# Expert ranks kept per group as int16 by the scalar engine, top-4 mask built from threshold compares, slot lookup moved to the routing steps

A Trainium2 kernel in raw Bass, reviewed for correctness before it was run.

## The reference

~~~python
import numpy as np
import jax
import jax.numpy as jnp
def _softmax(x, axis=-1):
    return jax.nn.softmax(x, axis=axis)
def _gelu(x):
    return jax.nn.gelu(x, approximate=True)
def _silu(x):
    return jax.nn.silu(x)
def _sigmoid(x):
    return jax.nn.sigmoid(x)
def _layernorm(x, axis=-1, eps=1e-05):
    m = jnp.mean(x, axis=axis, keepdims=True)
    v = jnp.var(x, axis=axis, keepdims=True)
    return (x - m) / jnp.sqrt(v + eps)
def _scatter_add(tgt, idx, src, axis=0):
    return tgt.at[idx].add(src)
def _segment_sum(src, seg, n):
    return jax.ops.segment_sum(src, seg, n)
kernel_name = 'mk_prb_d1_jaxref_r8_17d16a'
def setup_inputs(seed: int=0):
    np.random.seed(seed)
    _w = jnp.asarray
    def _L0_attn_setup():
        import jax, jax.numpy as jnp
        import numpy as np
        B, N, H = (2, 512, 256)
        NH, HD = (16, 128)
        BLK = 32
        EPS = 1e-06
        def _lightning_attn(x, slope_rate, w_qkv, w_gate, w_out, norm_w):
            b, n, _ = x.shape
            h, d = (NH, HD)
            nb = n // BLK
            qkv = jax.nn.silu(jnp.einsum('bnf,of->bno', x, w_qkv))
            qkv = qkv.reshape(b, n, h, 3 * d)
            q, k, v = jnp.split(qkv, 3, axis=-1)
            q = q.transpose(0, 2, 1, 3)
            k = k.transpose(0, 2, 1, 3)
            v = v.transpose(0, 2, 1, 3)
            s = slope_rate.astype(jnp.float32)
            arr = jnp.arange(1, BLK + 1, dtype=jnp.float32)
            q_decay = jnp.exp(-s * arr[:, None])
            k_decay = jnp.exp(-s * (BLK - arr)[:, None])
            idx = arr[:, None] - arr[None, :]
            diag_decay = jnp.where(idx >= 0, jnp.exp(-s * idx), 0.0)
            block_decay = jnp.exp(-s * BLK)
            qb = q.reshape(b, h, nb, BLK, d).transpose(2, 0, 1, 3, 4)
            kb = k.reshape(b, h, nb, BLK, d).transpose(2, 0, 1, 3, 4)
            vb = v.reshape(b, h, nb, BLK, d).transpose(2, 0, 1, 3, 4)
            def step(kv, blk):
                qi, ki, vi = blk
                o_inter = jnp.einsum('bhmd,bhde->bhme', qi * q_decay, kv)
                qk = jnp.einsum('bhmd,bhnd->bhmn', qi, ki) * diag_decay
                o_intra = jnp.einsum('bhmn,bhne->bhme', qk, vi)
                kv_new = block_decay * kv + jnp.einsum('bhmd,bhme->bhde', ki * k_decay, vi)
                return (kv_new, o_inter + o_intra)
            kv0 = jnp.zeros((b, h, d, d), dtype=jnp.float32)
            _, out = jax.lax.scan(step, kv0, (qb, kb, vb))
            out = out.transpose(1, 2, 0, 3, 4).reshape(b, h, n, d)
            out = out.transpose(0, 2, 1, 3).reshape(b, n, h * d)
            var = jnp.mean(out * out, axis=-1, keepdims=True)
            out = norm_w * (out * jax.lax.rsqrt(var + EPS))
            gate = jax.nn.sigmoid(jnp.einsum('bnf,of->bno', x, w_gate))
            return jnp.einsum('bno,fo->bnf', gate * out, w_out)
        key = jax.random.key(seed)
        ks = jax.random.split(key, 5)
        scale = 0.02
        x = jax.random.normal(ks[0], (B, N, H), dtype=jnp.float32)
        slopes = (1.0 / 2.0 ** (8.0 * np.arange(1, NH + 1) / NH)).astype(np.float32)
        slope_rate = jnp.asarray(slopes).reshape(NH, 1, 1)
        w_qkv = jax.random.normal(ks[1], (3 * NH * HD, H), dtype=jnp.float32) * scale
        w_gate = jax.random.normal(ks[2], (NH * HD, H), dtype=jnp.float32) * scale
        w_out = jax.random.normal(ks[3], (H, NH * HD), dtype=jnp.float32) * scale
        norm_w = jnp.ones((NH * HD,), dtype=jnp.float32)
        return {'hidden_states': x, 'slope_rate': slope_rate, 'w_qkv': w_qkv, 'w_gate': w_gate, 'w_out': w_out, 'norm_w': norm_w}
    _L0_attn_in = _L0_attn_setup()
    def _L0_ffn_setup():
        import jax, jax.numpy as jnp
        import numpy as np
        B, T, D = (2, 128, 256)
        E, F, K = (64, 64, 4)
        S, HS = (2, 64 * 4)
        key = jax.random.key(seed)
        ks = jax.random.split(key, 9)
        s = 0.02
        f32 = jnp.float32
        return {'x': jax.random.normal(ks[0], (B, T, D), f32), 'router_w': jax.random.normal(ks[1], (D, E), f32) * s, 'router_bias': jnp.zeros((E,), f32), 'wg': jax.random.normal(ks[2], (E, D, F), f32) * s, 'wu': jax.random.normal(ks[3], (E, D, F), f32) * s, 'wd': jax.random.normal(ks[4], (E, F, D), f32) * s, 'swg': jax.random.normal(ks[5], (S, D, HS), f32) * s, 'swu': jax.random.normal(ks[6], (S, D, HS), f32) * s, 'swd': jax.random.normal(ks[7], (S, HS, D), f32) * s}
    _L0_ffn_in = _L0_ffn_setup()
    _d = {'L0_attn_hidden_states': _L0_attn_in['hidden_states'], 'L0_attn_slope_rate': _L0_attn_in['slope_rate'], 'L0_attn_w_qkv': _L0_attn_in['w_qkv'], 'L0_attn_w_gate': _L0_attn_in['w_gate'], 'L0_attn_w_out': _L0_attn_in['w_out'], 'L0_attn_norm_w': _L0_attn_in['norm_w'], 'L0_ffn_router_w': _L0_ffn_in['router_w'], 'L0_ffn_router_bias': _L0_ffn_in['router_bias'], 'L0_ffn_wg': _L0_ffn_in['wg'], 'L0_ffn_wu': _L0_ffn_in['wu'], 'L0_ffn_wd': _L0_ffn_in['wd'], 'L0_ffn_swg': _L0_ffn_in['swg'], 'L0_ffn_swu': _L0_ffn_in['swu'], 'L0_ffn_swd': _L0_ffn_in['swd']}
    _x0 = _d['L0_attn_hidden_states']
    _d['L0_attn_hidden_states'] = jax.random.normal(jax.random.fold_in(jax.random.key(seed), 1), (2, 2048, 256), dtype=_x0.dtype)
    del _x0
    return _d
def reference(L0_attn_hidden_states, L0_attn_slope_rate, L0_attn_w_qkv, L0_attn_w_gate, L0_attn_w_out, L0_attn_norm_w, L0_ffn_router_w, L0_ffn_router_bias, L0_ffn_wg, L0_ffn_wu, L0_ffn_wd, L0_ffn_swg, L0_ffn_swu, L0_ffn_swd):
    def _L0_attn_ref(hidden_states, slope_rate, w_qkv, w_gate, w_out, norm_w):
        import jax, jax.numpy as jnp
        import numpy as np
        B, N, H = (2, 512, 256)
        NH, HD = (16, 128)
        BLK = 32
        EPS = 1e-06
        def _lightning_attn(x, slope_rate, w_qkv, w_gate, w_out, norm_w):
            b, n, _ = x.shape
            h, d = (NH, HD)
            nb = n // BLK
            qkv = jax.nn.silu(jnp.einsum('bnf,of->bno', x, w_qkv))
            qkv = qkv.reshape(b, n, h, 3 * d)
            q, k, v = jnp.split(qkv, 3, axis=-1)
            q = q.transpose(0, 2, 1, 3)
            k = k.transpose(0, 2, 1, 3)
            v = v.transpose(0, 2, 1, 3)
            s = slope_rate.astype(jnp.float32)
            arr = jnp.arange(1, BLK + 1, dtype=jnp.float32)
            q_decay = jnp.exp(-s * arr[:, None])
            k_decay = jnp.exp(-s * (BLK - arr)[:, None])
            idx = arr[:, None] - arr[None, :]
            diag_decay = jnp.where(idx >= 0, jnp.exp(-s * idx), 0.0)
            block_decay = jnp.exp(-s * BLK)
            qb = q.reshape(b, h, nb, BLK, d).transpose(2, 0, 1, 3, 4)
            kb = k.reshape(b, h, nb, BLK, d).transpose(2, 0, 1, 3, 4)
            vb = v.reshape(b, h, nb, BLK, d).transpose(2, 0, 1, 3, 4)
            def step(kv, blk):
                qi, ki, vi = blk
                o_inter = jnp.einsum('bhmd,bhde->bhme', qi * q_decay, kv)
                qk = jnp.einsum('bhmd,bhnd->bhmn', qi, ki) * diag_decay
                o_intra = jnp.einsum('bhmn,bhne->bhme', qk, vi)
                kv_new = block_decay * kv + jnp.einsum('bhmd,bhme->bhde', ki * k_decay, vi)
                return (kv_new, o_inter + o_intra)
            kv0 = jnp.zeros((b, h, d, d), dtype=jnp.float32)
            _, out = jax.lax.scan(step, kv0, (qb, kb, vb))
            out = out.transpose(1, 2, 0, 3, 4).reshape(b, h, n, d)
            out = out.transpose(0, 2, 1, 3).reshape(b, n, h * d)
            var = jnp.mean(out * out, axis=-1, keepdims=True)
            out = norm_w * (out * jax.lax.rsqrt(var + EPS))
            gate = jax.nn.sigmoid(jnp.einsum('bnf,of->bno', x, w_gate))
            return jnp.einsum('bno,fo->bnf', gate * out, w_out)
        return _lightning_attn(hidden_states, slope_rate, w_qkv, w_gate, w_out, norm_w)
    def _L0_ffn_ref(x, router_w, router_bias, wg, wu, wd, swg, swu, swd):
        import jax, jax.numpy as jnp
        import numpy as np
        B, T, D = (2, 128, 256)
        E, F, K = (64, 64, 4)
        S, HS = (2, 64 * 4)
        b, t, d = x.shape
        flat = x.reshape(b * t, d)
        n = flat.shape[0]
        logits = flat @ router_w
        scores = jax.nn.softmax(logits, axis=-1)
        _, topk_idx = jax.lax.top_k(logits + router_bias, K)
        topk_scores = jnp.take_along_axis(scores, topk_idx, axis=-1)
        topk_scores = topk_scores / topk_scores.sum(axis=-1, keepdims=True)
        comb = jnp.zeros((n, E), dtype=flat.dtype).at[jnp.arange(n)[:, None], topk_idx].set(topk_scores)
        g = jax.nn.silu(jnp.einsum('nd,edf->nef', flat, wg))
        u = jnp.einsum('nd,edf->nef', flat, wu)
        routed = jnp.einsum('ne,nef,efd->nd', comb, g * u, wd)
        sg = jax.nn.silu(jnp.einsum('nd,sdh->nsh', flat, swg))
        su = jnp.einsum('nd,sdh->nsh', flat, swu)
        shared = jnp.einsum('nsh,shd->nd', sg * su, swd)
        return (routed + shared).reshape(b, t, d)
    x = L0_attn_hidden_states
    xn = _layernorm(x, axis=-1)
    x = x + _L0_attn_ref(xn, L0_attn_slope_rate, L0_attn_w_qkv, L0_attn_w_gate, L0_attn_w_out, L0_attn_norm_w) + _L0_ffn_ref(xn, L0_ffn_router_w, L0_ffn_router_bias, L0_ffn_wg, L0_ffn_wu, L0_ffn_wd, L0_ffn_swg, L0_ffn_swu, L0_ffn_swd)
    return x
_drawn_inputs = setup_inputs
def setup_inputs(seed=0):
    import zlib
    import numpy as np
    out = dict(_drawn_inputs(seed))
    spreads = {'L0_attn_norm_w': (1.0, 0.6), 'L0_ffn_router_bias': (0.0, 0.8)}
    factors = {'L0_ffn_router_w': 8.0,
     'L0_ffn_wg': 8.0,
     'L0_ffn_wu': 8.0,
     'L0_ffn_wd': 8.0,
     'L0_attn_w_gate': 11.097,
     'L0_ffn_swg': 8.0,
     'L0_ffn_swu': 8.0,
     'L0_ffn_swd': 8.0}
    for name, (base, spread) in spreads.items():
        noise = np.random.default_rng([zlib.crc32(name.encode()), seed]).standard_normal(out[name].shape)
        drawn = base * np.exp(spread * noise) if base else spread * noise
        out[name] = jnp.asarray(drawn.astype(out[name].dtype))
    for name, factor in factors.items():
        out[name] = (out[name] * factor).astype(out[name].dtype)
    return out
~~~

## The kernel before

This version passed the check below.

Parts that the change does not touch are left out, as marked.

~~~python
from contextlib import ExitStack
import concourse.bass as bass
from concourse import mybir
F32 = mybir.dt.float32
F32R = mybir.dt.float32r
BF16 = mybir.dt.bfloat16
I32 = mybir.dt.int32
U32 = mybir.dt.uint32
ALU = mybir.AluOpType
ACT = mybir.ActivationFunctionType
AX = mybir.AxisListType
P = 128
B, N, D = 2, 2048, 256
T = B * N
KD = D // P
NH, HD = 16, 128
SB = 512
NSB = T // SB
CH = SB // P
SB_PER_SEQ = N // SB
NT = T // P
E, F, TOPK = 64, 64, 4
SLOT_TILES = T * TOPK // P + E
S, HS = 2, 256
FT = S * HS // P
LN_EPS = 1e-5
RMS_EPS = 1e-6
NSTEP = NH * NSB
SW = 2 * KD * 512 + FT * D
RING = 3
NPAIR = SLOT_TILES // 2
WE = KD * 2 * F
assert 2 * F == P
SHARED_COLS = (slice(0, 2 * KD * 512), slice(2 * KD * 512, SW))
GU = ((4, 5), (0, 1))
LINKS = 9
WC = KD * 4 * P
TAB = 2 * P + 2
SLOTS = NSTEP + 3
ROUTE0 = 1
EXPERT0 = ROUTE0 + 3 * NSB + 2
EXPERT1 = EXPERT0 + NPAIR // 2
FIRST_OUT = NSTEP - NSB
COMBINE = [s for s in range(EXPERT1 + 1, FIRST_OUT) if s % NSB != 4][:NT]
assert len(COMBINE) == NT
HEAD_BEFORE_ROWS = {2: 2, 5: 3, 7: 4}
TB = 32
BLK = P // TB
def updates_before(i, c):
    return (SB_PER_SEQ * CH - 1) * (i // SB_PER_SEQ) + CH * (i % SB_PER_SEQ) + c
def lightning_moe(nc, x, slope, wqkv, wgate, wout, norm_w, router_w, router_bias,
                  wexp, wdown, swg, swu, swd, out):
    xn_dram = nc.dram_tensor("xn_rows", [T, D], F32, kind="Internal").ap()
    slot_x = nc.dram_tensor("slot_x", [SLOT_TILES * P, D], F32, kind="Internal").ap()
    slot_y = nc.dram_tensor("slot_y", [SLOT_TILES * P, D], F32, kind="Internal").ap()
    tab_dram = nc.dram_tensor("decay_tables", [NH, P, TAB], F32, kind="Internal").ap()
    part = nc.dram_tensor("part", [T, D], F32, kind="Internal").ap()
    xz_dram = nc.dram_tensor("rows_turned", [2, P, BLK, 4 * TB], F32, kind="Internal").ap()
    part2 = nc.dram_tensor("part2", [T, D], F32, kind="Internal").ap()
    top = ExitStack()
    with top:
        def sem(name):
            return top.enter_context(nc.semaphore(name))
        def sb_in(stack):
            return lambda name, shape, dt=F32: stack.enter_context(nc.sbuf_tensor(name, shape, dt))
        bank = [top.enter_context(nc.psum_tensor(f"bank{i}", [P, 512], F32)) for i in range(8)]
# ... lines 67 to 72 left out
        wgt = keep("wgt", [P, NT, TOPK])
        etab = keep("etab", [1, 2 * P], I32)
        raw = keep("raw", [P, WC + D + 1 + TAB])
        rms = keep("rms", [P, NT])
        rmsv = keep("rmsv", [P, NT])
        mhalf = keep("mhalf", [P, CH])
        with ExitStack() as st:
            sb = sb_in(st)
            res = [sb(f"res{i}", [P, CH, D]) for i in range(2)]
        xs = [keep(f"xs{i}", [P, 2, D]) for i in range(2)]
        with ExitStack() as st:
            sb = sb_in(st)
            prod = sb("prod", [P, CH * TOPK, E])
            oh = sb("oh", [P, CH * TOPK, E], BF16)
            idxf = sb("idxf", [P, NT * TOPK])
            rank = sb("rank", [P, NT * TOPK])
            posf = sb("posf", [P, CH * TOPK])
            iota_e = sb("iota_e", [P, E])
            base2 = sb("base2", [P, E])
            pk = sb("pk", [P, NT, TOPK])
            ps4 = sb("ps4", [P, NT])
            pi4 = sb("pi4", [P, NT])
            ecl = sb("ecl", [P, 2])
        we = [keep(f"we{i}", [P, 2, WE]) for i in range(2)]
        wd = [keep(f"wd{i}", [P, D]) for i in range(2)]
        sg = keep("sg", [P, 2 * P])
        hT = keep("hT", [P, P])
        ys = [keep(f"ys{i}", [P, 2, D]) for i in range(2)]
        with ExitStack() as st:
            lc = sb_in(st)("lc", [P, NT, E])
        with ExitStack() as st:
            sb = sb_in(st)
            xz = sb("xz", [P, BLK, 2 * KD, TB])
            xsT = [sb(f"xsT{i}", [P, BLK, 2 * KD, TB]) for i in range(2)]
        yk = [keep(f"yk{i}", [P, TOPK, D]) for i in range(2)]
        xr = [keep(f"xr{i}", [P, D]) for i in range(2)]
        with ExitStack() as st:
            sb = sb_in(st)
            sraw = sb("sraw", [P, SW])
            dm = sb("dm", [P, P])
            swh = sb("swh", [P, SW], F32R)
            swl = sb("swl", [P, SW], F32R)
            xf = sb("xf", [P, KD, SB])
            tab = sb("tab", [P, NH, TAB])
            xin = [sb(f"xin{i}", [P, CH, D]) for i in range(RING)]
            xn = sb("xn", [P, CH, D])
            warm = sb("warm", [P, 1])
            zeros = sb("zeros", [P, 2 * D])
            rw = sb("rw", [P, KD, E])
            rbias = sb("rbias", [P, E])
            stat = sb("stat", [P, CH, 6])
            mv = sb("mv", [P, CH, 2])
            ve = sb("ve", [P, CH])
            rs = sb("rs", [P, CH])
            upper = sb("upper", [P, P], BF16)
            ones_bf = sb("ones_bf", [P, P], BF16)
            lgb = sb("lgb", [P, CH, E])
            m8 = sb("m8", [P, CH, 8])
            i8 = sb("i8", [P, CH, 8], U32)
            mx = sb("mx", [P, CH])
            mask = sb("mask", [P, CH, E], BF16)
            mgrp = sb("mgrp", [P, E])
            macc = sb("macc", [P, E], BF16)
            tot_a = sb("tot_a", [P, E], I32)
            tot_s = sb("tot_s", [P, E], I32)
            cnt = sb("cnt", [P, E])
            incl = sb("incl", [P, E])
            base = sb("base", [P, E])
            zero_e = sb("zero_e", [P, E])
            tcol = sb("tcol", [P, 2])
            le = sb("le", [P, 2, E])
            ecol = sb("ecol", [P, 2])
            slope_b = sb("slope_b", [P, NH])
            ns_all = sb("ns_all", [P, NH])
            dm0 = sb("dm0", [P, P])
            mrow = sb("mrow", [P, P])
            kcol = sb("kcol", [P, NH])
# ... lines 150 to 196 left out
        xl_ready = sem("xl_ready")
        logits_mm = sem("logits_mm")
        route = sem("route")
        lc_ready = sem("lc_ready")
        tab_stored = sem("tab_stored")
        slope_loaded = sem("slope_loaded")
        counted = sem("counted")
        base_step = sem("base_step")
        side_step = sem("side_step")
        pos_ready = sem("pos_ready")
        pk_ready = sem("pk_ready")
        pk_exp = sem("pk_exp")
        wgt_ready = sem("wgt_ready")
        mask_ready = sem("mask_ready")
        rank_mm = sem("rank_mm")
        macc_ready = sem("macc_ready")
        tot_mm = sem("tot_mm")
        etab_mm = sem("etab_mm")
        ecl_ready = sem("ecl_ready")
        routed = sem("routed")
        swh_ready = sem("swh_ready")
        swl_ready = sem("swl_ready")
        sgu_mm = sem("sgu_mm")
        ssg_ready = sem("ssg_ready")
        sh_ready = sem("sh_ready")
        shh_ready = sem("shh_ready")
        shl_ready = sem("shl_ready")
        down_mm = sem("down_mm")
        part_ready = sem("part_ready")
        part_stored = sem("part_stored")
        raw_loaded = sem("raw_loaded")
# ... lines 228 to 280 left out
        xn_grp = xn_dram.rearrange("(g c p) d -> g p c d", c=CH, p=P)
        part_grp = part.rearrange("(g c p) d -> g p c d", c=CH, p=P)
        part2_grp = part2.rearrange("(g c p) d -> g p c d", c=CH, p=P)
        xn_tile = xn_dram.rearrange("(t p) d -> t p d", p=P)
        part_tile = part.rearrange("(t p) d -> t p d", p=P)
        part2_tile = part2.rearrange("(t p) d -> t p d", p=P)
        out_grp = out.rearrange("(g c p) d -> g p c d", c=CH, p=P)
        slot_x_pair = slot_x.rearrange("(t c p) d -> t p c d", c=2, p=P)
        slot_y_pair = slot_y.rearrange("(t c p) d -> t p c d", c=2, p=P)
        zero_parts = slot_x.rearrange("(q p n r) d -> q p n (r d)", q=NSB, p=P, r=2)
        ch = [slice(c * P, (c + 1) * P) for c in range(CH)]
        def at(ap, i):
            rest = " ".join("abc"[1:len(ap.shape) - 1])
            return ap[bass.ds(i, 1)].rearrange(f"o a {rest} -> (o a) {rest}")
        xz_back = xz_dram.rearrange("s (a i) b m -> s b i a m", i=TB)
        def tok(b):
            return slice(b * SB, (b + 1) * SB)
        def chunks(ap):
            return ap.rearrange("p (c m) -> p c m", c=CH)
        def per_chunk(ap):
            return ap.unsqueeze(1).to_broadcast([P, CH, ap.shape[-1]])
        def first_phase_stored(eng):
            eng.wait_ge(part_stored, 16 * NSB)
            eng.wait_ge(xn_stored, 16 * NSB)
            eng.wait_ge(slots_zero, 16 * NSB)
            eng.wait_ge(tab_stored, 16)
        block = top.enter_context(nc.Block())
        @block.sync
        def _(sp):
            sp.dma_start(slope_b[:], slope.partition_broadcast(P)).then_inc(slope_loaded, 16)
            sp.dma_start(xin[0][:], x_grp[0]).then_inc(x_loaded[0], 16)
# ... lines 312 to 375 left out
            for r in range(CH):
                sp.wait_ge(scattered[r], 16 * TOPK * NT // CH)
            for q in range(2):
                load_rows(q)
# ... lines 380 to 420 left out
        def _(pool):
# ... lines 422 to 425 left out
            pool.iota(mrow[:], [[1, P]], base=1, channel_multiplier=0, **exact).then_inc(pool_step, 1)
            pool.iota(kcol[:], [[0, NH]], base=P - 1, channel_multiplier=-1, **exact).then_inc(pool_step, 1)
            pool.iota(iota_e[:], [[1, E]], base=0, channel_multiplier=0, **exact).then_inc(pool_step, 1)
            pool.iota(tcol[:], [[P, 2]], base=0, channel_multiplier=1, **exact).then_inc(pool_step, 1)
            pool.wait_ge(pool_step, 7)
            pool.affine_select(out=ident[:], in_=ident[:], pattern=[[-1, P]], compare_op=ALU.not_equal, fill=1.0,
# ... lines 432 to 438 left out
            def normalise(g):
# ... lines 440 to 444 left out
                for c in range(CH):
                    pool.tensor_scalar(xn[:, c, :], xin[g % RING][:, c, :], mv[:, c, 0:1], rs[:, c:c + 1],
                                       ALU.subtract, ALU.mult).then_inc(xn_ready, 1)
            deviations(0)
            pool.wait_ge(tables, 2)
# ... lines 450 to 453 left out
            for q in range(NSB):
                pool.wait_ge(pos_ready, q + 1)
                pool.nop(nofuse=True)
                for r in range(CH):
                    pool.wait_ge(row_loaded[r], 16 * (q + 1))
                    for k in range(TOPK):
                        pool.indirect_dma_start(out=slot_x, out_offset=bass.IndirectOffsetOnAxis(pos[:, q * CH + r, k:k + 1], 0),
                                                in_=xs[r // 2][:, r % 2, :], in_offset=None).then_inc(scattered[r], 16)
            for q in range(NPAIR):
                pool.wait_ge(xz_ready, q + 1)
# ... lines 464 to 473 left out
            for t in range(NT):
# ... lines 475 to 477 left out
                for k in range(TOPK):
                    pool.indirect_dma_start(out=yk[r][:, k, :], out_offset=None, in_=slot_y,
                                            in_offset=bass.IndirectOffsetOnAxis(pos[:, t, k:k + 1], 0)).then_inc(gathered[r], 16)
            for b in range(NSB):
                pool.wait_ge(rmsv_ready, b + 1)
                pool.tensor_tensor(rms[:, b * CH:(b + 1) * CH], rmsv[:, b * CH:(b + 1) * CH], mhalf[:], ALU.pow).then_inc(rms_ready, 1)
        @block.scalar
        def _(act):
            def rows_T(g):
# ... lines 487 to 489 left out
                for k in range(KD):
                    act.copy(xh[:, k, tok(g)], bank[k][:]).then_inc(xh_ready, 1)
                for k in range(KD):
                    act.copy(xf[:, k, :], bank[k][:]).then_inc(xf_ready, 1)
            act.wait_ge(dve_const, 3)
            act.activation(tab[:, :, P:2 * P], tab[:, :, P:2 * P], ACT.Exp).then_inc(tables, 1)
            act.activation(tab[:, :, 2 * P], karg[:], ACT.Exp).then_inc(tab_ready, 1)
            act.activation(tab[:, :, 2 * P + 1], ns_all[:], ACT.Exp, scale=float(P)).then_inc(tab_ready, 1)
            def split_shared(i):
                part_cols = SHARED_COLS[i]
                act.wait_ge((sraw_loaded, sdown_loaded)[i], (64, 16)[i])
                act.copy(swh[:, part_cols], sraw[:, part_cols]).then_inc(swh_ready, 1)
            split_shared(0)
            rows_T(0)
# ... lines 504 to 506 left out
            def group(g, more):
# ... lines 508 to 512 left out
                def high(ft):
                    act.wait_ge(sh_ready, g * FT + ft + 1)
                    if ft == 0:
                        act.wait_ge(down_mm, 2 * g)
                    act.copy(shh[:, ft, :], sh[ft % 2]).then_inc(shh_ready, 1)
                act.activation(warm[:], ones[:], ACT.Silu)
                gate(0)
                high(0)
                gate(1)
                high(1)
                act.dma_start(at(zero_parts, g), zeros[:].unsqueeze(1).to_broadcast([P, SLOT_TILES // 2 // NSB, 2 * D])).then_inc(slots_zero, 16)
                gate(2)
                high(2)
                gate(3)
                high(3)
                if more:
                    rows_T(g + 1)
            act.wait_ge(dve_const, 5)
            for g in range(NSB - 1):
                group(g, True)
            def split_high_in(h):
                act.wait_ge(raw_loaded, 80 * (h + 1))
                act.copy(wh[h % 2][:, 0:WC], raw[:, 0:WC]).then_inc(wh_ready, 1)
            def split_high_out(h):
                act.wait_ge(wos_ready, h + 1)
                act.copy(wh[h % 2][:, WC:WC + D], wos[:]).then_inc(wh_ready, 1)
            split_high_in(0)
            split_high_out(0)
            group(NSB - 1, False)
            def silu_kv(i, half):
                act.wait_ge((k_mm, v_mm)[half], i + 1)
                if half == 0 and i >= 2:
                    act.wait_ge(kp_ready, i - 1)
                    act.wait_ge(o_mm, i - 1)
                act.activation(kv[i % 2][:, 2 * half:2 * half + 2, :].rearrange("p c n -> p (c n)"), bank[half][:],
                               ACT.Silu).then_inc((k_silu, v_silu)[half], 1)
            def silu_q(i):
                act.wait_ge(q_mm, i + 1)
# ... lines 551 to 557 left out
            def copy_kT(i):
                act.wait_ge(kT_mm, i + 1)
                act.copy(kT[:], bank[2][:]).then_inc(kT_ready, 1)
            def square_o(j):
                act.wait_ge(o_mm, j + 1)
                act.wait_ge(ssq_added, j)
                act.activation(o2[:], bank[4][:], ACT.Square).then_inc(o2_ready, 1)
            def high_og(j):
                act.wait_ge(og_ready, j + 1)
                act.wait_ge(out_mm, KD * j)
                act.copy(ogh[:], og[:]).then_inc(ogh_ready, 1)
            def silu_pair(q):
                act.wait_ge(gu_mm, q + 1)
                act.activation(sg[F:2 * F, :], bank[7][0:F, 0:2 * P], ACT.Silu).then_inc(sg_ready, 1)
            def result(q):
                act.wait_ge(y_mm, q + 1)
                act.wait_ge(y_stored[q % 2], 16 * (q // 2))
                for j in range(2):
                    ins = act.copy(ys[q % 2][:, j, :], bank[6 + j][:, 0:D])
                ins.then_inc(ys_ready, 1)
            for s in range(NSTEP + 1):
                experts = EXPERT0 <= s < EXPERT1
# ... lines 580 to 612 left out
        def _(dve):
# ... lines 614 to 618 left out
            dve.wait_ge(pool_step, 7)
            dve.tensor_scalar(ns_all[:], slope_b[:], -1.0, None, ALU.mult).then_inc(route, 1)
            dve.tensor_scalar(dm0[:], dm[:], 0.0, None, ALU.max).then_inc(dve_const, 1)
            dve.wait_ge(route, 1)
            dve.tensor_tensor(karg[:], kcol[:], ns_all[:], ALU.mult).then_inc(dve_const, 1)
            NCONST = 1
            def decay_args(cols_, row):
# ... lines 626 to 628 left out
            def statistics(g, q, u):
# ... lines 630 to 637 left out
                dve.wait_ge(aggr_done, CH * (g + 1))
                dve.tensor_scalar(ve[:], mv[:, :, 1], LN_EPS, None, ALU.add).then_inc(var_ready, 1)
            def rows_low(g):
                dve.wait_ge(xf_ready, KD * (g + 1))
# ... lines 642 to 652 left out
            for c in range(CH):
                dve.tensor_scalar(xn[:, c, :], xin[0][:, c, :], mv[:, c, 0:1], rs[:, c:c + 1],
                                  ALU.subtract, ALU.mult).then_inc(xn_ready, 1)
            shared_rest(0)
            dve.wait_ge(dve_const, 3)
# ... lines 658 to 662 left out
            def group(g, q, u, more):
                n = [0]
                def link(ins):
                    n[0] += 1
                    ins.then_inc(route, 1)
                    dve.wait_ge(route, NCONST + g * LINKS + n[0])
                def shared(ft):
                    j = g * FT + ft
                    dve.wait_ge(ssg_ready, j + 1)
                    if ft >= 2:
                        dve.wait_ge(shl_ready, j - 1)
                    dve.tensor_tensor(sh[ft % 2], ssg[ft % 2], bank[GU[ft % 2][1]][:], ALU.mult).then_inc(sh_ready, 1)
                def shared_low(ft):
                    j = g * FT + ft
# ... lines 677 to 680 left out
                link(dve.tensor_reduce(mx[:], lg, AX.X, ALU.max))
                dve.tensor_tensor(lc[:, bass.ds(g * CH, CH), :], lg, mx[:].unsqueeze(2).to_broadcast([P, CH, E]), ALU.subtract).then_inc(lc_ready, 1)
                link(dve.tensor_tensor(lgb[:], lg, per_chunk(rbias[:]), ALU.add))
                dve.nop(nofuse=True)
                for c in range(CH):
                    ins = dve.max(m8[:, c, :], lgb[:, c, :])
                    link(ins) if c == CH - 1 else None
                dve.nop(nofuse=True)
                for c in range(CH):
                    ins = dve.max_index(i8[:, c, :], m8[:, c, :], lgb[:, c, :])
                    link(ins) if c == CH - 1 else None
                idx = idxf[:, bass.ds(g * CH * TOPK, CH * TOPK)]
                link(dve.tensor_copy(idx.rearrange("p (c k) -> p c k", c=CH), i8[:, :, 0:TOPK]))
                shared(0)
                if more:
                    statistics(g + 1, q + (u + 1) // RING, (u + 1) % RING)
                shared(1)
                link(dve.tensor_tensor(oh[:], iota_e[:].unsqueeze(1).to_broadcast([P, CH * TOPK, E]),
                                       idx.unsqueeze(2).to_broadcast([P, CH * TOPK, E]), ALU.is_equal))
                shared_low(0)
                shared_low(1)
                shared(2)
                dve.nop(nofuse=True)
                with nc.allow_low_precision(reason="counts below 256 are exact"):
                    dve.tensor_reduce(mask[:], oh[:].rearrange("p (c k) e -> p c e k", k=TOPK), AX.X, ALU.add).then_inc(mask_ready, 1)
                shared_low(2)
                shared(3)
                shared_low(3)
                dve.wait_ge(rank_mm, g + 1)
                rk = bank[3][:, 0:CH * E].rearrange("p (c e) -> p c e", c=CH)
                oh4 = oh[:].rearrange("p (c k) e -> p c k e", k=TOPK)
                prod4 = prod[:].rearrange("p (c k) e -> p c k e", k=TOPK)
                link(dve.tensor_tensor(prod4, oh4, rk.unsqueeze(2).to_broadcast([P, CH, TOPK, E]), ALU.mult))
                dve.nop(nofuse=True)
                link(dve.tensor_reduce(rank[:, bass.ds(g * CH * TOPK, CH * TOPK)], prod[:], AX.X, ALU.add))
                link(dve.tensor_reduce(mgrp[:], mask[:].rearrange("p c e -> p e c"), AX.X, ALU.add))
                dve.tensor_tensor(macc[:], macc[:], mgrp[:], ALU.add).then_inc(macc_ready, 1)
                assert n[0] == LINKS, n
                if more:
                    rows_low(g + 1)
                dve.wait_ge(part_stored, 16 * g)
                for c in range(CH):
                    dve.wait_ge(down_mm, 2 * g + c // 2 + 1)
                    half = (c % 2) * D
                    dve.tensor_tensor(res4[:, c, :], xin[u][:, c, :], bank[6 + c // 2][:, half:half + D],
                                      ALU.add).then_inc(part_ready, 1)
            def scale_out(h):
                dve.wait_ge(raw_loaded, 80 * (h + 1))
                dve.tensor_scalar(wos[:], raw[:, WC:WC + D], raw[:, WC + D:WC + D + 1], 0.5,
                                  ALU.mult, ALU.mult).then_inc(wos_ready, 1)
            def split_low_in(h):
                dve.wait_ge(wh_ready, 2 * (h + 1))
# ... lines 733 to 742 left out
            done = [0]
            def link(ins):
                done[0] += 1
                ins.then_inc(base_step, 1)
                dve.wait_ge(base_step, done[0])
            def count_slots():
                dve.wait_ge(tot_mm, 1)
                dve.tensor_scalar(tot_a[:], bank[3][:, CH * E:CH * E + E], float(P - 1), None, ALU.add).then_inc(counted, 1)
                dve.wait_ge(counted, 1)
                link(dve.tensor_single_scalar(tot_s[:], tot_a[:], P.bit_length() - 1, ALU.logical_shift_right))
# ... lines 753 to 757 left out
                    link(dve.tensor_scalar(le[:, j, :], incl[:], tcol[:, j:j + 1], None, ALU.is_le))
                link(dve.tensor_reduce(ecol[:], le[:], AX.X, ALU.add))
                dve.tensor_scalar(ecl[:], ecol[:], float(E - 1), None, ALU.min).then_inc(ecl_ready, 1)
            routing_ops = [0]
            def side(ins):
                routing_ops[0] += 1
                ins.then_inc(side_step, 1)
                return routing_ops[0]
            def choose(values):
                return side(dve.tensor_tensor(prod[:].rearrange("p (c k) e -> p c k e", k=TOPK),
                                              oh[:].rearrange("p (c k) e -> p c k e", k=TOPK), values, ALU.mult))
            def route_first(q):
                idx = idxf[:, q * CH * TOPK:(q + 1) * CH * TOPK]
                n = side(dve.tensor_tensor(oh[:], iota_e[:].unsqueeze(1).to_broadcast([P, CH * TOPK, E]),
                                           idx.unsqueeze(2).to_broadcast([P, CH * TOPK, E]), ALU.is_equal))
                dve.wait_ge(side_step, n)
                choose(base2[:].unsqueeze(1).unsqueeze(1).to_broadcast([P, CH, TOPK, E]))
            def route_second(q):
                dve.wait_ge(side_step, routing_ops[0])
                n = side(dve.tensor_reduce(posf[:], prod[:], AX.X, ALU.add))
                dve.wait_ge(side_step, n)
                dve.tensor_tensor(pos[:, q * CH:(q + 1) * CH, :].rearrange("p t k -> p (t k)"), posf[:],
                                  rank[:, q * CH * TOPK:(q + 1) * CH * TOPK], ALU.add).then_inc(pos_ready, 1)
                choose(lc[:, q * CH:(q + 1) * CH, :].unsqueeze(2).to_broadcast([P, CH, TOPK, E]))
            def route_third(q):
                dve.wait_ge(side_step, routing_ops[0])
                dve.tensor_reduce(pk[:, q * CH:(q + 1) * CH, :].rearrange("p c k -> p (c k)"), prod[:], AX.X, ALU.add).then_inc(pk_ready, 1)
            def weights():
                dve.wait_ge(pk_exp, 1)
                n = side(dve.tensor_reduce(ps4[:], pk[:], AX.X, ALU.add))
                dve.wait_ge(side_step, n)
                n = side(dve.reciprocal(pi4[:], ps4[:]))
                dve.wait_ge(side_step, n)
                dve.tensor_tensor(wgt[:], pk[:], pi4[:].unsqueeze(2).to_broadcast([P, NT, TOPK]), ALU.mult).then_inc(wgt_ready, 1)
            def routing(s):
                if s == 0:
                    count_slots()
                elif s < ROUTE0 + 3 * NSB:
# ... lines 796 to 809 left out
            def combine(t):
# ... lines 811 to 814 left out
                for k in range(TOPK):
                    dve.wait_ge(summed, TOPK * t + k)
                    dve.scalar_tensor_tensor(xr[r][:], yk[r][:, k, :], wgt[:, t, k:k + 1], xr[r][:],
                                             ALU.mult, ALU.add).then_inc(summed, 1)
            def add_squares(d):
                dve.wait_ge(o2_ready, d + 1)
# ... lines 821 to 823 left out
                else:
                    dve.wait_ge(ssq_added, d - NSB + 1)
                    dve.tensor_tensor(q, q, o2[:], ALU.add).then_inc(ssq_added, 1)
            def decay_scores(j):
                dve.wait_ge(s_mm, j + 1)
                dve.tensor_tensor(chunks(sm[:]), chunks(bank[2][:]), per_chunk(hc[j // NSB % 2][:, 0:P]),
                                  ALU.mult).then_inc(sm_ready, 1)
            def update_state(j):
                bd = hc[j // NSB % 2][:, 2 * P + 1:2 * P + 2]
                first, last = j % SB_PER_SEQ == 0, j % SB_PER_SEQ == SB_PER_SEQ - 1
                dve.wait_ge(kv_mm, j + 1)
                for c in range(CH - 1 if last else CH):
                    new = state[j % 2][:, c + 1, :] if c < CH - 1 else state[(j + 1) % 2][:, 0, :]
                    add = bank[3][:, ch[c]]
                    if first and c == 0:
                        dve.tensor_copy(new, add).then_inc(state_step, 1)
                    else:
                        dve.wait_ge(state_step, updates_before(j, c))
                        dve.scalar_tensor_tensor(new, state[j % 2][:, c, :], bd, add, ALU.mult, ALU.add).then_inc(state_step, 1)
            def decay_keys(i):
                dve.wait_ge(w_ready, i // NSB + 1)
                dve.wait_ge(v_silu, i + 1)
                dve.tensor_scalar(chunks(kp[:]), kv[i % 2][:, :, 0:HD], hc[i // NSB % 2][:, 2 * P:2 * P + 1], None,
                                  ALU.mult).then_inc(kp_ready, 1)
            def decay_queries(i):
                dve.wait_ge(q_silu, i + 1)
                dve.tensor_tensor(chunks(qp[i % 2][:]), chunks(qT[:]), per_chunk(hc[i // NSB % 2][:, P:2 * P]),
                                  ALU.mult).then_inc(qp_ready, 1)
            def gate_o(j):
                dve.wait_ge(tanh_done, j + 1)
                dve.wait_ge(o2_ready, j + 1)
                dve.scalar_tensor_tensor(og[:], tg[:], 1.0, bank[4][:], ALU.add, ALU.mult).then_inc(og_ready, 1)
            def low_og(j):
                dve.wait_ge(ogh_ready, j + 1)
                dve.tensor_tensor(ogl[:], og[:], ogh[:].bitcast(F32), ALU.subtract).then_inc(ogl_ready, 1)
            def add_out(d, k):
# ... lines 860 to 863 left out
                else:
                    dve.wait_ge(acc_added, KD * (d - NSB) + k + 1)
                    dve.tensor_tensor(a, a, bank[5][:], ALU.add).then_inc(acc_added, 1)
            def turn_rows(q):
                dve.wait_ge(pair_rows_loaded[q % 2], 16 * (q // 2 + 1))
                dve.wait_ge(xz_stored, 16 * q)
                dve.transpose(xz[:], xs[q % 2][:].rearrange("p t (k b i) -> p b (t k) i", b=BLK, i=TB)).then_inc(xz_ready, 1)
            def gated(q):
                dve.wait_ge(sg_ready, q + 1)
                for j in range(2):
                    dve.tensor_tensor(hT[j * F:(j + 1) * F, :], sg[F:2 * F, j * P:(j + 1) * P],
                                      bank[7][F:2 * F, j * P:(j + 1) * P], ALU.mult).then_inc(hT_ready, 1)
            def mean_squares(b):
                dve.wait_ge(rms_mm, b + 1)
                dve.tensor_scalar(rmsv[:, b * CH:(b + 1) * CH], bank[6][:, 0:CH], 1.0 / (NH * HD), RMS_EPS,
                                  ALU.mult, ALU.add).then_inc(rmsv_ready, 1)
            def last_sum(b):
                dve.wait_ge(accT_mm, b + 1)
                dve.wait_ge(rms_ready, b + 1)
                dve.wait_ge(res_loaded[b % 2], 16 * (b // 2 + 1))
                for c in range(CH):
                    o = res[b % 2][:, c, :]
                    src = bank[6 + c // 2][:, (c % 2) * D:(c % 2 + 1) * D]
                    dve.scalar_tensor_tensor(o, src, rms[:, b * CH + c:b * CH + c + 1], o, ALU.mult, ALU.add).then_inc(final, 1)
            for s in range(SLOTS):
                experts = EXPERT0 <= s < EXPERT1
# ... lines 890 to 935 left out
        def _(pe):
# ... lines 937 to 948 left out
            def group(g, more):
                pe.wait_ge(xf_ready, KD * (g + 1))
                pe.wait_ge(mask_ready, g)
                for c in range(CH):
                    for k in range(KD):
# ... lines 954 to 958 left out
                for ft in range(FT):
                    j = g * FT + ft
                    if ft >= 2:
                        pe.wait_ge(sh_ready, j - 1)
                    elif ft == 1:
                        pe.wait_ge(sh_ready, FT * g)
                    for i in range(2):
                        dst = bank[GU[ft % 2][i]][:]
                        for k in range(KD):
                            c0 = (i * KD + k) * 512 + ft * P
                            lh, ll = swh[:, c0:c0 + P], swl[:, c0:c0 + P]
                            pe.matmul(dst, lh, xh[:, k, tok(g)], start=(k == 0), stop=False)
                            pe.matmul(dst, lh, xl[:, k, tok(g)], start=False, stop=False)
                            mm = pe.matmul(dst, ll, xh[:, k, tok(g)], start=False, stop=(k == KD - 1))
                    mm.then_inc(sgu_mm, 1)
                pe.wait_ge(mask_ready, g + 1)
                pe.wait_ge(macc_ready, g + 1)
                for c in range(CH):
                    o = bank[3][:, c * E:(c + 1) * E]
                    pe.matmul(o, upper[:], mask[:, c, :], start=True, stop=False)
                    for j in range(c):
                        pe.matmul(o, ones_bf[:], mask[:, j, :], start=False, stop=False)
                    mm = pe.matmul(o, ones_bf[:], macc[:], start=False, stop=True)
                mm.then_inc(rank_mm, 1)
                def down(c, fts):
                    dst = bank[6 + c // 2][:, (c % 2) * D:(c % 2 + 1) * D]
                    for ft in fts:
                        c0 = 2 * KD * 512 + ft * D
                        rh, rl = swh[:, c0:c0 + D], swl[:, c0:c0 + D]
                        lh, ll = shh[:, ft, c * P:(c + 1) * P], shl[:, ft, c * P:(c + 1) * P]
                        pe.matmul(dst, lh, rh, start=(ft == 0), stop=False)
                        pe.matmul(dst, lh, rl, start=False, stop=False)
                        mm = pe.matmul(dst, ll, rh, start=False, stop=(ft == FT - 1))
# ... lines 992 to 1006 left out
            def project(dst, h, which, b):
# ... lines 1008 to 1014 left out
                return mm
            def project_kv(i, half):
                h, b = divmod(i, NSB)
                if half == 0:
# ... lines 1019 to 1023 left out
                for c in range(2 * half, 2 * half + 2):
                    dst = bank[half][:, (c % 2) * 2 * HD:(c % 2 + 1) * 2 * HD]
                    t = slice(b * SB + c * P, b * SB + (c + 1) * P)
                    for k in range(KD):
# ... lines 1028 to 1032 left out
                        mm = pe.matmul(dst, ll, rh, start=False, stop=(k == KD - 1))
                mm.then_inc((k_mm, v_mm)[half], 1)
            def project_q(i):
                pe.wait_ge(k_silu, i + 1)
# ... lines 1037 to 1040 left out
            def turn_keys(i):
                pe.wait_ge(sm_ready, i)
                pe.wait_ge(mask_ready, NSB)
                for c in range(CH):
                    mm = pe.transpose(bank[2][:, ch[c]], kv[i % 2][:, c, 0:HD], ident[:])
                mm.then_inc(kT_mm, 1)
            def scores(j):
                pe.wait_ge(q_silu, j + 1)
                pe.wait_ge(kT_ready, j + 1)
                for c in range(CH):
                    mm = pe.matmul(bank[2][:, ch[c]], kT[:, ch[c]], qT[:, ch[c]], start=True, stop=True)
                mm.then_inc(s_mm, 1)
            def keys_values(j):
                pe.wait_ge(kp_ready, j + 1)
                pe.wait_ge(counted, 1)
                pe.wait_ge(state_step, updates_before(j, 0))
                for c in range(CH - 1 if j % SB_PER_SEQ == SB_PER_SEQ - 1 else CH):
                    mm = pe.matmul(bank[3][:, ch[c]], kp[:, ch[c]], kv[j % 2][:, c, HD:2 * HD], start=True, stop=True)
                mm.then_inc(kv_mm, 1)
            def attend(j):
                pe.wait_ge(sm_ready, j + 1)
                pe.wait_ge(qp_ready, j + 1)
                pe.wait_ge(og_ready, j)
                for c in range(CH):
                    empty = j % SB_PER_SEQ == 0 and c == 0
                    mm = pe.matmul(bank[4][:, ch[c]], kv[j % 2][:, c, HD:2 * HD], sm[:, ch[c]], start=True, stop=empty)
                    if not empty:
                        pe.wait_ge(state_step, updates_before(j, c))
                        mm = pe.matmul(bank[4][:, ch[c]], state[j % 2][:, c, :], qp[j % 2][:, ch[c]], start=False, stop=True)
                mm.then_inc(o_mm, 1)
            def project_out(d, f):
# ... lines 1072 to 1077 left out
                pe.matmul(bank[5][:], lh, ogl[:], start=False, stop=False)
                pe.matmul(bank[5][:], ll, ogh[:], start=False, stop=True).then_inc(out_mm, 1)
            def gate_up(q):
                pe.wait_ge(routed, 1)
# ... lines 1082 to 1095 left out
            def total_counts():
                pe.wait_ge(macc_ready, NSB + 1)
                pe.matmul(bank[3][:, CH * E:CH * E + E], ones_bf[:], macc[:], start=True, stop=True).then_inc(tot_mm, 1)
            def expert_table():
                pe.wait_ge(ecl_ready, 1)
# ... lines 1101 to 1160 left out
def kernel(**inputs):
# ... lines 1162 to 1186 left out
    args = [nc.dram_tensor(k, v.shape, mybir.dt.from_np(v.dtype), kind="ExternalInput").ap() for k, v in arrays.items()]
    args.append(nc.dram_tensor("out_rows", (T, D), F32, kind="ExternalOutput").ap())
# ... lines 1189 to 1192 left out
~~~

## The change

The change takes work off the vector engine in the first phase. The top-4 mask now comes straight from the biased logits, the fourth maximum and the fourth index, so the one-hot matrix is no longer built in each group. The scalar engine copies each group's rank matrix out of PSUM into int16 storage that shares space with later buffers. The routing steps add the expert base to those ranks and pick the slot with the one-hot product they already form.

~~~diff
--- before.py
+++ after.py
@@ -4,8 +4,9 @@
 F32 = mybir.dt.float32
 F32R = mybir.dt.float32r
 BF16 = mybir.dt.bfloat16
 I32 = mybir.dt.int32
+I16 = mybir.dt.int16
 U32 = mybir.dt.uint32
 ALU = mybir.AluOpType
 ACT = mybir.ActivationFunctionType
 AX = mybir.AxisListType
@@ -32,9 +33,9 @@
 WE = KD * 2 * F
 assert 2 * F == P
 SHARED_COLS = (slice(0, 2 * KD * 512), slice(2 * KD * 512, SW))
 GU = ((4, 5), (0, 1))
-LINKS = 9
+LINKS = 8
 WC = KD * 4 * P
 TAB = 2 * P + 2
 SLOTS = NSTEP + 3
 ROUTE0 = 1
@@ -84,23 +85,26 @@
             sb = sb_in(st)
             prod = sb("prod", [P, CH * TOPK, E])
             oh = sb("oh", [P, CH * TOPK, E], BF16)
             idxf = sb("idxf", [P, NT * TOPK])
-            rank = sb("rank", [P, NT * TOPK])
             posf = sb("posf", [P, CH * TOPK])
             iota_e = sb("iota_e", [P, E])
             base2 = sb("base2", [P, E])
             pk = sb("pk", [P, NT, TOPK])
             ps4 = sb("ps4", [P, NT])
             pi4 = sb("pi4", [P, NT])
             ecl = sb("ecl", [P, 2])
+            slot_of = sb("slot_of", [P, CH, E])
+            rank_a = sb("rank_a", [P, NT // 2, E], I16)
         we = [keep(f"we{i}", [P, 2, WE]) for i in range(2)]
         wd = [keep(f"wd{i}", [P, D]) for i in range(2)]
         sg = keep("sg", [P, 2 * P])
         hT = keep("hT", [P, P])
         ys = [keep(f"ys{i}", [P, 2, D]) for i in range(2)]
         with ExitStack() as st:
-            lc = sb_in(st)("lc", [P, NT, E])
+            sb = sb_in(st)
+            lc = sb("lc", [P, NT, E])
+            rank_b = sb("rank_b", [P, NT // 2, E], I16)
         with ExitStack() as st:
             sb = sb_in(st)
             xz = sb("xz", [P, BLK, 2 * KD, TB])
             xsT = [sb(f"xsT{i}", [P, BLK, 2 * KD, TB]) for i in range(2)]
@@ -130,8 +134,10 @@
             m8 = sb("m8", [P, CH, 8])
             i8 = sb("i8", [P, CH, 8], U32)
             mx = sb("mx", [P, CH])
             mask = sb("mask", [P, CH, E], BF16)
+            upto = sb("upto", [P, CH, E])
+            level = sb("level", [P, CH, E])
             mgrp = sb("mgrp", [P, E])
             macc = sb("macc", [P, E], BF16)
             tot_a = sb("tot_a", [P, E], I32)
             tot_s = sb("tot_s", [P, E], I32)
@@ -208,8 +214,9 @@
         pk_exp = sem("pk_exp")
         wgt_ready = sem("wgt_ready")
         mask_ready = sem("mask_ready")
         rank_mm = sem("rank_mm")
+        rank_kept = sem("rank_kept")
         macc_ready = sem("macc_ready")
         tot_mm = sem("tot_mm")
         etab_mm = sem("etab_mm")
         ecl_ready = sem("ecl_ready")
@@ -292,8 +299,11 @@
         def at(ap, i):
             rest = " ".join("abc"[1:len(ap.shape) - 1])
             return ap[bass.ds(i, 1)].rearrange(f"o a {rest} -> (o a) {rest}")
         xz_back = xz_dram.rearrange("s (a i) b m -> s b i a m", i=TB)
+        def rank_rows(g):
+            half = NSB // 2
+            return (rank_a, rank_b)[g // half][:, (g % half) * CH:(g % half + 1) * CH, :]
         def tok(b):
             return slice(b * SB, (b + 1) * SB)
         def chunks(ap):
             return ap.rearrange("p (c m) -> p c m", c=CH)
@@ -524,8 +534,10 @@
                 gate(2)
                 high(2)
                 gate(3)
                 high(3)
+                act.wait_ge(rank_mm, g + 1)
+                act.copy(rank_rows(g), bank[3][:, 0:CH * E].rearrange("p (c e) -> p c e", c=CH)).then_inc(rank_kept, 1)
                 if more:
                     rows_T(g + 1)
             act.wait_ge(dve_const, 5)
             for g in range(NSB - 1):
@@ -694,27 +706,29 @@
                 shared(0)
                 if more:
                     statistics(g + 1, q + (u + 1) // RING, (u + 1) % RING)
                 shared(1)
-                link(dve.tensor_tensor(oh[:], iota_e[:].unsqueeze(1).to_broadcast([P, CH * TOPK, E]),
-                                       idx.unsqueeze(2).to_broadcast([P, CH * TOPK, E]), ALU.is_equal))
+                last = idx.rearrange("p (c k) -> p c k", c=CH)[:, :, TOPK - 1:TOPK]
+                link(dve.tensor_tensor(upto[:], per_chunk(iota_e[:]), last.to_broadcast([P, CH, E]), ALU.is_le))
+                dve.nop(nofuse=True)
+                for c in range(CH):
+                    ins = dve.scalar_tensor_tensor(level[:, c, :], lgb[:, c, :], m8[:, c, TOPK - 1:TOPK], upto[:, c, :],
+                                                   ALU.is_ge, ALU.mult)
+                    link(ins) if c == CH - 1 else None
+                dve.nop(nofuse=True)
+                for c in range(CH):
+                    ins = dve.scalar_tensor_tensor(mask[:, c, :], lgb[:, c, :], m8[:, c, TOPK - 1:TOPK], level[:, c, :],
+                                                   ALU.is_gt, ALU.max)
+                ins.then_inc(mask_ready, 1)
+                dve.wait_ge(mask_ready, g + 1)
+                link(dve.tensor_reduce(mgrp[:], mask[:].rearrange("p c e -> p e c"), AX.X, ALU.add))
                 shared_low(0)
                 shared_low(1)
                 shared(2)
-                dve.nop(nofuse=True)
-                with nc.allow_low_precision(reason="counts below 256 are exact"):
-                    dve.tensor_reduce(mask[:], oh[:].rearrange("p (c k) e -> p c e k", k=TOPK), AX.X, ALU.add).then_inc(mask_ready, 1)
                 shared_low(2)
                 shared(3)
                 shared_low(3)
                 dve.wait_ge(rank_mm, g + 1)
-                rk = bank[3][:, 0:CH * E].rearrange("p (c e) -> p c e", c=CH)
-                oh4 = oh[:].rearrange("p (c k) e -> p c k e", k=TOPK)
-                prod4 = prod[:].rearrange("p (c k) e -> p c k e", k=TOPK)
-                link(dve.tensor_tensor(prod4, oh4, rk.unsqueeze(2).to_broadcast([P, CH, TOPK, E]), ALU.mult))
-                dve.nop(nofuse=True)
-                link(dve.tensor_reduce(rank[:, bass.ds(g * CH * TOPK, CH * TOPK)], prod[:], AX.X, ALU.add))
-                link(dve.tensor_reduce(mgrp[:], mask[:].rearrange("p c e -> p e c"), AX.X, ALU.add))
                 dve.tensor_tensor(macc[:], macc[:], mgrp[:], ALU.add).then_inc(macc_ready, 1)
                 assert n[0] == LINKS, n
                 if more:
                     rows_low(g + 1)
@@ -769,16 +783,18 @@
             def route_first(q):
                 idx = idxf[:, q * CH * TOPK:(q + 1) * CH * TOPK]
                 n = side(dve.tensor_tensor(oh[:], iota_e[:].unsqueeze(1).to_broadcast([P, CH * TOPK, E]),
                                            idx.unsqueeze(2).to_broadcast([P, CH * TOPK, E]), ALU.is_equal))
+                if q == 0:
+                    dve.wait_ge(rank_kept, NSB)
+                n = side(dve.tensor_tensor(slot_of[:], rank_rows(q), per_chunk(base2[:]), ALU.add))
                 dve.wait_ge(side_step, n)
-                choose(base2[:].unsqueeze(1).unsqueeze(1).to_broadcast([P, CH, TOPK, E]))
+                choose(slot_of[:].unsqueeze(2).to_broadcast([P, CH, TOPK, E]))
             def route_second(q):
                 dve.wait_ge(side_step, routing_ops[0])
                 n = side(dve.tensor_reduce(posf[:], prod[:], AX.X, ALU.add))
                 dve.wait_ge(side_step, n)
-                dve.tensor_tensor(pos[:, q * CH:(q + 1) * CH, :].rearrange("p t k -> p (t k)"), posf[:],
-                                  rank[:, q * CH * TOPK:(q + 1) * CH * TOPK], ALU.add).then_inc(pos_ready, 1)
+                dve.tensor_copy(pos[:, q * CH:(q + 1) * CH, :].rearrange("p t k -> p (t k)"), posf[:]).then_inc(pos_ready, 1)
                 choose(lc[:, q * CH:(q + 1) * CH, :].unsqueeze(2).to_broadcast([P, CH, TOPK, E]))
             def route_third(q):
                 dve.wait_ge(side_step, routing_ops[0])
                 dve.tensor_reduce(pk[:, q * CH:(q + 1) * CH, :].rearrange("p c k -> p (c k)"), prod[:], AX.X, ALU.add).then_inc(pk_ready, 1)
@@ -972,8 +988,9 @@
                             mm = pe.matmul(dst, ll, xh[:, k, tok(g)], start=False, stop=(k == KD - 1))
                     mm.then_inc(sgu_mm, 1)
                 pe.wait_ge(mask_ready, g + 1)
                 pe.wait_ge(macc_ready, g + 1)
+                pe.wait_ge(rank_kept, g)
                 for c in range(CH):
                     o = bank[3][:, c * E:(c + 1) * E]
                     pe.matmul(o, upper[:], mask[:, c, :], start=True, stop=False)
                     for j in range(c):
@@ -1052,8 +1069,9 @@
                 mm.then_inc(s_mm, 1)
             def keys_values(j):
                 pe.wait_ge(kp_ready, j + 1)
                 pe.wait_ge(counted, 1)
+                pe.wait_ge(rank_kept, NSB)
                 pe.wait_ge(state_step, updates_before(j, 0))
                 for c in range(CH - 1 if j % SB_PER_SEQ == SB_PER_SEQ - 1 else CH):
                     mm = pe.matmul(bank[3][:, ch[c]], kp[:, ch[c]], kv[j % 2][:, c, HD:2 * HD], start=True, stop=True)
                 mm.then_inc(kv_mm, 1)
~~~

## The check

The check is the build for the chip, then a run in the instruction-level simulator with its race detector on. The run must end, and the outputs must be finite and agree with the reference within bounds. The ways it can end:

A. it passes
B. a data race: two accesses to the same memory (SBUF, PSUM or DRAM) that nothing orders, a PSUM bank conflict among them
C. a semaphore race: a wait that different increments can meet, or an increment or clear that is not ordered with a wait and can change what the wait sees
D. deadlock or hang: instructions wait on each other for ever, whether the build finds the cycle, the simulator stops, or the run times out
E. NaN or inf turns up in an output or on the way
F. wrong values: finite, but they differ from the reference by more than the check allows
G. a read of memory that was never written or still holds another tile's data, or an access out of bounds
H. the build refuses the kernel: no space, an operand or instruction that the hardware rules do not allow, or a check of the builder such as low-precision accumulation
I. the chip stops the program with an error

## The review, before the run

**Mask.** `upto`, `level` and `mask` compute `lgb > m8[3]`, or `lgb >= m8[3]` with the expert index at most the fourth chosen index. This gives four ones per token, and a tie at the threshold goes to the lower indices. `upto` and `level` are each linked before they are read. `dve.wait_ge(mask_ready, g + 1)` precedes the `mgrp` reduction. The values are 0 and 1, exact in bf16, and no low-precision reduction remains.

**Link count.** The links are mx, lgb, max, max_index, idx, upto, level and mgrp. That is 8, equal to `LINKS = 8`.

**Reuse of mask and macc.** The vector engine still waits `rank_mm >= g + 1` before it updates `macc`, and so before the next `mask`. PE waits `mask_ready` and `macc_ready`. `mask_ready` now fires earlier, but still after every read of the logits. Safe.

**Deadlock.** ACT now waits `rank_mm >= g + 1` before `rows_T(g + 1)`. PE issues the rank matmuls after the four gate/up blocks. Those need `sh_ready` only for blocks 0 and 1, and the mask comes before `shared(2)`. PE's `rank_kept >= g` refers to the previous group's copy. No cycle.

**Numerics.** Ranks are at most 4096, so int16 holds them. `slot_of` and the sum over the one-hot are exact in fp32. `pos` is converted to uint32 as before.

**Routing steps.** `side` counts the new `slot_of` add. `choose` waits for `slot_of`, and `route_second` waits for the last `choose` before anything is overwritten. `rank_kept >= NSB` at q == 0 covers all eight copies.

**Space and aliasing.**
- The routing stack is about 11,080 bytes under 11,776 bytes of we/wd/sg/hT/ys.
- `lc` plus `rank_b` is 8192 + 2048 = 10,240 bytes, exactly `yk` plus `xr`.
- `rank_b` now lies on `xr`. The gathers follow the scatters and hence `pos_ready` of 8, after the last rank read; the `xr` loads are not shown and should follow too.
- `rank_a` and `slot_of` lie under `ys`, first written after expert matmuls that depend on the scatter.
- `upto` and `level` move the later first-phase tensors by 2 KiB. The second-phase layout over them is not shown, so this is a smaller doubt.

**PSUM bank 3: the least trusted place.** Its reader used to be the vector engine. That engine read the ranks before its own `macc` add, so `macc_ready` also meant that the bank had been read. Now ACT reads `bank[3][:, 0:CH * E]` after `rank_mm`, while the vector engine goes from the same `rank_mm` directly to `macc`. These two run side by side.

For groups 0 to 6, `pe.wait_ge(rank_kept, g)` repairs the order before the next rank matmul. After group 7 the next writer of bank 3 is `total_counts`. It waits only `pe.wait_ge(macc_ready, NSB + 1)` and writes columns 256 to 319. `macc_ready` of 9 says nothing about ACT's copy for g = 7.

The columns differ, but the bank and partitions are the same. The Trainium skill's PSUM page says that a TensorE write and a ScalarE read of one bank and quadrant collide even at disjoint columns. `count_slots` then reads the bank on the vector engine, and that read must be ordered after ACT's read as well. The kernel itself orders such read pairs elsewhere: `gate_o` waits `o2_ready` before it reads bank 4.

The new `rank_kept >= NSB` wait stands in `keys_values`. There `kp_ready` already implies it, through `v_silu` and ACT's program order. `total_counts` must come earlier, since `keys_values` waits `counted`.

The `down` matmuls depend on `shh`, which ACT finishes before the rank copy, and on `shl`, which the vector engine forms from `shh`, so they add no order. Only a call to `total_counts` after `project_q(0)`, whose `k_silu` wait follows the copy, would close the gap. That call site is not shown. An early call, so that slot counting can start, looks likelier.

Chances: A 36, B 50, C 2, D 3, E 1, F 3, G 2, H 3, I 0.

Forecast: B

## The result

The version failed with a data race.

~~~text
PsumBankConflict: PSUM bank conflict (core 0): PE WRITE(bank3) and the earlier Activation READ(bank3) both use PSUM bank 3, partitions 0-31, and nothing orders them: the earlier instruction is Activation instruction #128 and engine PE is only synchronized with Activation instructions through #127. Two engines may not access one 2048-byte PSUM bank within the same 32-partition quadrant at the same time, reads included and whether or not their bytes overlap (here partitions 0-127 on Activation and 0-127 on PE): the bank is one single-ported RAM per partition and the hardware does not arbitrate. On trn2 the NEFF runs to completion and NRT reports TRAINIUM_NC_ERROR_TYPE_PSUM_COLLISION (NRT_EXEC_COMPLETED_WITH_ERR, code 1004), a colliding read can return corrupted data and a colliding Activation or DVE write is mostly dropped; measured for every pairing of a PE write, an Activation read or write and a DVE read or write in one block, clean across quadrants and across banks. Order the two with a semaphore wait, or put them on different banks. (neuron-cc's scheduler fences such pairs, in a pass concourse does not run; Tile serializes the accesses to each PSUM bank.)
Prior Instruction I-6622 : ACT TensorCopy wait:S[rank_mm]>=8 out=[dt.int16@rank_b_set+768:[[1024, 128], [1, 256]]] in=[dt.float32@bank3_set:[[512, 128], [1, 256]]]  update:S[rank_kept]++1
Current Instruction I-16773 :  PE Matmult wait:S[macc_ready]>=9 out=[dt.float32@bank3_set+256:[[512, 128], [1, 64]]] in=[dt.bfloat16@macc_set:[[64, 128], [1, 64]], dt.bfloat16@ones_bf_set:[[128, 128], [1, 128]]] start_tensor_calc=True stop_tensor_calc=True tile_size=(128, 128) tile_position=(0, 0)  update:S[tot_mm]++1
~~~

## The repair

A later version passed the same check. Against the failing version:

~~~diff
--- before.py
+++ after.py
@@ -1064,19 +1064,18 @@
             def scores(j):
                 pe.wait_ge(q_silu, j + 1)
                 pe.wait_ge(kT_ready, j + 1)
                 for c in range(CH):
                     mm = pe.matmul(bank[2][:, ch[c]], kT[:, ch[c]], qT[:, ch[c]], start=True, stop=True)
                 mm.then_inc(s_mm, 1)
             def keys_values(j):
                 pe.wait_ge(kp_ready, j + 1)
                 pe.wait_ge(counted, 1)
-                pe.wait_ge(rank_kept, NSB)
                 pe.wait_ge(state_step, updates_before(j, 0))
                 for c in range(CH - 1 if j % SB_PER_SEQ == SB_PER_SEQ - 1 else CH):
                     mm = pe.matmul(bank[3][:, ch[c]], kp[:, ch[c]], kv[j % 2][:, c, HD:2 * HD], start=True, stop=True)
                 mm.then_inc(kv_mm, 1)
             def attend(j):
                 pe.wait_ge(sm_ready, j + 1)
                 pe.wait_ge(qp_ready, j + 1)
                 pe.wait_ge(og_ready, j)
                 for c in range(CH):
@@ -1107,18 +1106,19 @@
                 mm.then_inc(gu_mm, 1)
             def down(q):
                 pe.wait_ge(hT_ready, 2 * (q + 1))
                 for j in range(2):
                     ps = slice(j * F, (j + 1) * F)
                     mm = pe.matmul(bank[6 + j][:, 0:D], hT[ps, :], wd[q % 2][ps, :], start=True, stop=True)
                 mm.then_inc(y_mm, 1)
             def total_counts():
                 pe.wait_ge(macc_ready, NSB + 1)
+                pe.wait_ge(rank_kept, NSB)
                 pe.matmul(bank[3][:, CH * E:CH * E + E], ones_bf[:], macc[:], start=True, stop=True).then_inc(tot_mm, 1)
             def expert_table():
                 pe.wait_ge(ecl_ready, 1)
                 pe.wait_ge(part_ready, CH * NSB)
                 for j in range(2):
                     mm = pe.matmul(bank[6][0:1, j * P:(j + 1) * P], ecl[:, j:j + 1], ident[:], start=True, stop=True)
                 mm.then_inc(etab_mm, 1)
             def squares(b):
                 pe.wait_ge(ys_ready, NPAIR)
~~~

## Which parts matter

Each of these was run through the same check:

- only the part of the repair at lines 1073 to 1073 (from `pe.wait_ge(rank_kept, NSB)`) of the failing version: failed with a data race, as before
- only the part of the repair at lines 1116 to 1116 (from `pe.matmul(bank[3][:, CH * E:CH * E + E], ones_bf[:], macc[:], start=Tr`) of the failing version: passed the check

## Why

The fault is a missing order between two engines on PSUM bank 3 at the end of the first phase. The change gives the bank a new reader, and one of the bank's next writers still waits only for the old reader's chain.

The reader is ACT: `act.wait_ge(rank_mm, g + 1)` followed by `act.copy(rank_rows(g), bank[3][:, 0:CH * E]...)`. The writer is the matmul in `total_counts`, which waits only `pe.wait_ge(macc_ready, NSB + 1)` and writes `bank[3][:, CH * E:CH * E + E]`.

Before the change the vector engine read the ranks from bank 3 into `prod`. The link on that instruction made it wait for completion before it went on to the `macc` add. An arrived `macc_ready` therefore also meant that the bank had been read.

After the change the vector engine waits `rank_mm` and goes directly to `macc`, while ACT waits on the same `rank_mm` and does the reading. The two run in parallel. `macc_ready` no longer says that bank 3 has been read.

The message fits group 7. The copy waits `S[rank_mm]>=8` and writes `rank_b_set+768`. For g = 7, `rank_rows` picks `rank_b` from row (7 % 4) * 4 = 12, and 12 * 64 is 768. The matmul waits `S[macc_ready]>=9`, which is `NSB + 1`, and updates `tot_mm`, so it is `total_counts`.

Its columns 256 to 319 do not overlap the copy's 0 to 255. The bank and partitions are shared, and that is what the checker tests. PE was ordered after Activation only through #127, one instruction short of the copy. That fits PE having waited for work that ACT does just before the copy, such as the `shh` copy in `high(3)`, though the trace does not name #127.

Earlier groups are covered. In the code shown, the next writer after the copy of group g is the rank matmul of group g + 1. The change put `pe.wait_ge(rank_kept, g)` in front of the rank matmuls, which in trip g + 1 asks for g + 1 copies. No such trip follows group 7.

For the last copy the change placed `pe.wait_ge(rank_kept, NSB)` in `keys_values`. That is too late. Before it, `keys_values` waits `counted`, which the vector engine raises after `tot_mm`, which the unguarded matmul raises. The wait can only be met on PE after the conflicting write has been done.

The repair adds `pe.wait_ge(rank_kept, NSB)` to `total_counts`. The run of that part alone passed, so this one line is the cure. It is a real order: `rank_kept` is attached to the copy itself, and PE holds the matmul until all eight copies have signalled. It also orders the vector engine's read in `count_slots` behind ACT's read, since that read waits `tot_mm`.

Removing the wait from `keys_values` is clean-up. Alone it left the same race, and with the wait kept the kernel passed. There the order already follows through `counted`, and also through `kp_ready`, `v_silu` and ACT's program order.

The evidence does not show how close in time the two accesses come.

## On a chip

The fault can do harm on a chip: the Trainium skill's PSUM page says a TensorE write and a ScalarE read of one bank and quadrant that overlap in time collide even at disjoint columns, end with status 1004, and mostly give the reader wrong data. Here that could corrupt group 7's ranks and so the slots of its tokens. Whether the two accesses really overlap there depends on timing that nothing shown measures, and no chip run is shown.

## The review in hindsight

The review named the pair that the tool reported: ACT's rank copy for g = 7 against the `total_counts` matmul. The deciding step was asking what `macc_ready` used to imply: "That engine read the ranks before its own `macc` add, so `macc_ready` also meant that the bank had been read."

It then found that `rank_kept, g` covers only trips that have a following group, and that the wait in `keys_values` comes behind `counted`. It also treated disjoint columns of one bank as a conflict.

The doubt it kept, where `total_counts` is called, rested on lines left out. The tool's "only synchronized with Activation instructions through #127" settles that doubt and agrees with its remark that the `down` matmuls reach only as far as ACT's work before the copy. No real flaw affects the forecast.

## What to carry to other kernels

When a read of a PSUM bank moves to another engine, list every later writer and reader of that bank and check each wait again. A semaphore that used to imply "the bank has been read" may now only say that the old engine has gone on.

Check that the first later access on each other engine is ordered after the moved read, and look especially past the last trip of the loop, where the per-trip guard no longer runs. Work by bank and quadrant, since disjoint columns do not make two engines' accesses safe.
